# A change to a kernel

A Trainium2 kernel in raw Bass. Each change is traced through the code before it is run; then its result is given, and at the end why.

## The inputs

From the reference program:

~~~python
kernel_name = 'mk_hybrid_d2_jaxref_r8_c460b9'
~~~

The reference program's inputs, by name, type and shape:

~~~text
L0_attn_a_x: float32 [1, 2048, 256]
L0_attn_a_Wq: float32 [256, 256]
L0_attn_a_Wk: float32 [256, 256]
L0_attn_a_Wv: float32 [256, 256]
L0_attn_a_Wo: float32 [256, 256]
L0_attn_b_Wq: float32 [256, 256]
L0_attn_b_Wk: float32 [256, 256]
L0_attn_b_Wv: float32 [256, 256]
L0_attn_b_Wo: float32 [256, 256]
L0_ffn_w_gate: float32 [1024, 256]
L0_ffn_w_up: float32 [1024, 256]
L0_ffn_w_down: float32 [256, 1024]
L1_attn_a_W_attn: float32 [256, 768]
L1_attn_a_W_proj: float32 [256, 256]
L1_attn_a_lambda_q1: float32 [256]
L1_attn_a_lambda_k1: float32 [256]
L1_attn_a_lambda_q2: float32 [256]
L1_attn_a_lambda_k2: float32 [256]
L1_attn_b_Wkv: float32 [256, 64]
L1_attn_b_Wkup: float32 [64, 256]
L1_attn_b_Wvup: float32 [64, 256]
L1_attn_b_Wq: float32 [256, 256]
L1_attn_b_Wqr: float32 [256, 64]
L1_attn_b_Wkr: float32 [64, 64]
L1_attn_b_Wo: float32 [256, 256]
L1_ffn_weight: float32 [256, 256]
L1_ffn_scale: float32 [256]
~~~

## The kernel

This version passes the check below. Parts that the changes do not touch are left out, as marked.

~~~python
from contextlib import ExitStack
import numpy as np
import concourse.bass as bass
from concourse import mybir
F32 = mybir.dt.float32
BF16 = mybir.dt.bfloat16
I32 = mybir.dt.int32
ALU = mybir.AluOpType
ACT = mybir.ActivationFunctionType
AX = mybir.AxisListType
P = 128
T, D, HID = 2048, 256, 1024
H, DH = 16, 16
NB = T // P
CH = 512
NC = T // CH
BPC = CH // P
KD = D // P
HG = 4
NG = H // HG
W1 = 1024
PARTS = 3
SROWS = 6 * DH
# ... lines 24 to 29 left out
LOWEST = -3.0e38
# ... lines 31 to 34 left out
SETS = 3
RING2 = 3
class Count:
    def __init__(self, base=0):
        self.base, self.k = base, 0
# ... lines 40 to 42 left out
class Layer:
    def __init__(self, name, causal, zeros, rope, sem):
        self.name, self.causal, self.zeros, self.rope = name, causal, zeros, rope
        self.units = []
        self.chunk_last = []
        for c in range(NC):
            for sb in range(BPC * (c + 1) if causal else NB):
                self.units.append(("s", c, sb, max(0, sb - BPC * c) * P if causal else 0))
            if zeros:
                self.units += [("e", c, None, 0), ("m", c, None, 0)]
            self.chunk_last.append(len(self.units) - 1)
        self.jobs = []
        for tb in range(NB):
            end = (tb + 1) * P if causal else T
# ... lines 57 to 62 stand in the diff
        self.masked = [u for u, x in enumerate(self.units) if x[0] == "m" or (x[0] == "s" and self.diagonal(u))]
        self.mask_no = {u: HG * n for n, u in enumerate(self.masked)}
        self.n_mask = HG * len(self.masked)
        self.n_unit = len(self.units)
        self.chunk_first = [0] + [u + 1 for u in self.chunk_last[:-1]]
        self.plan()
        ring = lambda steps: sum(s[0] in ("mtr", "otr") or (s[0] == "max" and s[2] == 0) for s in steps)
        self.r_first, self.r_stage = ring(self.first), ring(self.stage)
# ... lines 71 to 73 left out
        self.chain_stage = NC * (CHAIN_NEG + CHAIN_OUT)
        s = lambda x: sem(f"{name}_{x}")
        self.stack_in = s("stack_in")
        self.max_rows_in = s("max_rows_in")
        self.rope_in = s("rope_in")
        self.slot_ready = s("slot_ready")
# ... lines 80 to 85 stand in the diff
        self.out_saved = s("out_saved")
        self.v_ready = s("v_ready")
        self.suffix_ready = s("suffix_ready")
        self.chain = s("chain")
    def diagonal(self, u):
        kind, c, sb, off = self.units[u]
# ... lines 92 to 102 stand in the diff
                chunk_end[c] = sum(x[0] for x in ones)
        total = sum(x[0] for x in ones)
# ... lines 105 to 111 stand in the diff
                twos.append((4.3 * width(k) if self.units[k][0] == "s" else 6.0, ("pv", k)))
        whole = sum(x[0] for x in twos)
        start, run = {}, 0.0
        for cost, step in twos:
            if step[0] == "score" and step[1] in self.chunk_first and step[2] == 0:
                start[self.chunk_first.index(step[1])] = run / whole
# ... lines 118 to 127 left out
        def merge(ahead):
            steps, late, run, given, at = [], [], 0.0, 0.0, 0
            for cost, step in twos:
# ... lines 131 to 140 left out
                if step[0] == "pv" and step[1] in self.chunk_last:
                    c = self.chunk_last.index(step[1])
                    steps.append(("save", c))
                    late.append((run + 6.0, ("otr", c)))
            steps += [s for _, s in ahead[at:]]
            return steps + [s for _, s in late]
# ... lines 147 to 152 stand in the diff
def build(nc, a, out):
    nc.disable_value_cache = True
    ctx = ExitStack()
    with ctx:
        def sb(name, shape, dt=F32):
            return ctx.enter_context(nc.sbuf_tensor(name, shape, dt))
        def sem(name):
            return ctx.enter_context(nc.semaphore(name))
        X = sb("X", [P, NB, D])
        HT = sb("HT", [P, NC, KD, CH])
        ON = HT[:].rearrange("p c k t -> p (c k t)").rearrange("p (b d) -> p b d", d=D)
        VALL = sb("VALL", [P, NB, D])
        VG = sb("VG", [P, NB, HG, 2 * DH])
        QF = sb("QF", [P, 2 * HG * T // 2])
        KF = sb("KF", [P, 2 * HG * T // 2])
        QS = QF[:].bitcast(BF16)
        KS = KF[:].bitcast(BF16)
        PF = sb("PF", [P, SETS * HG * CH])
        PT = PF[:].rearrange("p (u j t) -> p u j t", u=SETS, j=HG)
        WA = sb("WA", [P, 6144])
        WB = sb("WB", [P, 4096])
        WC = sb("WC", [P, 3072])
        MASKS = sb("MASKS", [P, 2, W1], BF16)
        JUNK = sb("JUNK", [P, W1], BF16)
# ... lines 177 to 192 left out
        PS = ctx.enter_context(nc.psum_tensor("PS", [P, 8 * CH], F32))
        bank = lambda b, n=CH, o=0: PS[:, b * CH + o:b * CH + o + n]
# ... lines 195 to 214 left out
        WAT = WB[:, 0:1536].rearrange("p (k n) -> p k n", k=KD)
        W1A = {"q": sq(WB, 1536), "k": sq(WB, 2048), "v": WAT[:, :, 2 * D:3 * D], "o": sq(WB, 2560)}
        FG = WC[:, 0:2048].rearrange("p (b j d) -> p b j d", b=NB, j=HG)
        W2 = {"q": sq(WC, 0), "o": sq(WC, 512)}
        WN = sq(WC, 1024)
        SCALE = WC[:, 1536:1792]
        WKV = WC[:, 1792:1920].rearrange("p (k n) -> p k n", k=KD)
        WQR = [WC[:, 1920 + 128 * i:2048 + 128 * i].rearrange("p (k n) -> p k n", k=KD) for i in range(2)]
        WKR = [WC[0:LATENT, 2176 + 64 * i:2240 + 64 * i] for i in range(2)]
# ... lines 224 to 229 stand in the diff
               "down": QF[:, 6144:8192].rearrange("p (r m) -> p r m", r=KD)}
        NATL = {x: PF[:, 512 * i:512 * (i + 1)].rearrange("p (e d) -> p e d", e=KD) for i, x in enumerate(("q", "k", "v", "o"))}
        LV = PF[:, 3072:4096].rearrange("p (i d) -> p i d", d=D)
        L0 = Layer("a", True, True, False, sem)
        L1 = Layer("b", False, False, False, sem)
# ... lines 235 to 240 stand in the diff
        w_nat_in = sem("w_nat_in")
        w0_in = sem("w0_in")
        w1_in = sem("w1_in")
        w2_in = sem("w2_in")
        lam_in = sem("lam_in")
        rope_tab_in = sem("rope_tab_in")
        const_ready = sem("const_ready")
        gp = sem("gp")
        d_ready, d_free = sem("d_ready"), sem("d_free")
        a_ready, a_free = sem("a_ready"), sem("a_free")
        tanh_ready = sem("tanh_ready")
        v_used = sem("v_used")
        norm_ready = sem("norm_ready")
        split_ready = sem("split_ready")
        parts_ready = sem("parts_ready")
        parts_out = [sem("parts_out0"), sem("parts_out1")]
        n2_ready, n2_tanh = sem("n2_ready"), sem("n2_tanh")
        lam_dots, lam_exp, lam_done = sem("lam_dots"), sem("lam_exp"), sem("lam_done")
        perm_done = sem("perm_done")
        l1w_free = sem("l1w_free")
# ... lines 261 to 277 stand in the diff
            if steps is None:
                D_COUNT[kind], A_COUNT[kind] = d_total, a_total
                continue
# ... lines 281 to 288 stand in the diff
                pending = k in HAS_NORM
        L_KEY = {"a": "A", "b": "B", "c": "C"}
        block = ctx.enter_context(nc.Block())
        STACK_DMAS = 16 * 12
        ROW_DMAS = 16 * HG
        PARTS_ORDER = [("q", 0), ("q", 1), ("k", 0), ("k", 1)]
        N_CONST = 8
        passed = {n: sem(f"passed_{n}") for n in ("sp", "pool", "dve")}
        def settled(name, engine):
            engine.sem_inc(passed[name], 1)
        @block.sync
        def _(sp):
            xv = a["x"].rearrange("o (b p) d -> p (o b) d", p=P)
            for c in range(NC):
                sp.dma_start(X[:, BPC * c:BPC * (c + 1), :], xv[:, BPC * c:BPC * (c + 1), :]).then_inc(x_ins[c], 16)
            km = lambda w: w.rearrange("(k p) n -> p k n", p=P)
            for x in ("q", "k", "v", "o"):
                sp.dma_start(W0[x], km(a["L0a_" + x])).then_inc(w0_in, 16)
            sp.dma_start(NAT["gate"], km(a["gate"])).then_inc(w_nat_in, 16)
            sp.dma_start(NAT["up"], km(a["up"])).then_inc(w_nat_in, 16)
            sp.dma_start(NAT["down"], km(a["down"])).then_inc(w_nat_in, 16)
            for x in ("q", "k", "v", "o"):
                sp.dma_start(NATL[x], km(a["L0b_" + x])).then_inc(w_nat_in, 16)
            for i, x in enumerate(("lq1", "lk1", "lq2", "lk2")):
                sp.dma_start(LV[:, i, :], a[x].partition_broadcast(P)).then_inc(lam_in, 16)
            sp.dma_start(SEL[:], a["rows"]).then_inc(lam_in, 16)
            parts = Count()
            def parts_to_dram(dst, rows):
                n = parts.next() - 1
                sp.wait_ge(parts_ready, n + 1)
                sp.dma_start(dst, STG[0:rows, n % 2, :, :]).then_inc(parts_out[n % 2], 16)
# ... lines 320 to 327 left out
            def load_stacks(L, group, parity):
                def rows(w, i):
                    x = scr[L.name, w][i, bass.ds(group * (HG * DH), HG * DH), :]
                    return x.rearrange("(j d) t -> d j t", d=DH)
                for dst, w, order in ((QS, "q", (0, 0, 0, 1, 1, 2)), (KS, "k", (0, 1, 2, 0, 1, 0))):
                    for n, i in enumerate(order):
                        x = dst[n * DH:(n + 1) * DH, bass.ds(parity * (HG * T), HG * T)]
                        sp.dma_start(x.rearrange("d (j t) -> d j t", j=HG), rows(w, i)).then_inc(L.stack_in, 16)
            def max_rows(L, parity, c, ring):
                sp.wait_ge(L.slot_free, ring)
                settled("sp", sp)
                n = PARTS * BPC
# ... lines 340 to 363 stand in the diff
                    sp.wait_ge(L.pv_done, (g + 1) * L.n_unit)
                    sp.wait_ge(L.stack_in, (g + 2) * STACK_DMAS)
                    settled("sp", sp)
# ... lines 367 to 373 stand in the diff
                    if kind == "A":
                        sp.wait_ge(L0.pv_done, NG * L0.n_unit)
                        for dst, src in ((W2["q"], km(a["L1b_q"])), (W2["o"], km(a["L1b_o"])), (WN, km(a["hyp_w"])),
                                         (SCALE, a["hyp_scale"].partition_broadcast(P)),
                                         (WKV, km(a["kv"])), (WKUP, a["kup"]), (WVUP, a["vup"])):
                            sp.dma_start(dst, src).then_inc(w2_in, 16)
                        half = ROPE // 2
                        for i in range(2):
                            for h in range(2):
                                o = half * (h if i == 0 else 1 - h)
                                dst = slice(o, o + half)
                                src = slice(half * h, half * (h + 1))
                                sp.dma_start(WQR[i][:, :, dst], km(a["qr"])[:, :, src]).then_inc(w2_in, 16)
                                sp.dma_start(WKR[i][:, dst], a["kr"][:, src]).then_inc(w2_in, 16)
                    continue
                for k, c, d0, a0 in steps:
                    if (k, c) == ("p1", 0):
                        sp.wait_ge(l1w_free, 1)
                        sp.dma_start(WAT, km(a["attn"])).then_inc(w1_in, 16)
                        sp.dma_start(W1A["o"], km(a["proj"])).then_inc(w1_in, 16)
                    if (k, c) == ("p2", 0):
                        sp.wait_ge(L1.pv_done, NG * L1.n_unit)
                        sp.dma_start(COS, a["cos"]).then_inc(rope_tab_in, 16)
# ... lines 397 to 402 stand in the diff
                        sp.dma_start(ov[:, BPC * c:BPC * (c + 1), :], X[:, BPC * c:BPC * (c + 1), :]).then_inc(out_dma, 16)
            sp.wait_ge(out_dma, 16 * NC)
        @block.gpsimd
        def _(pool):
            g_ = nc.gpsimd
# ... lines 408 to 420 left out
            constant(g_.affine_select(out=MASKS[:, 0, W1 - P:W1], in_=MASKS[:, 0, W1 - P:W1], compare_op=ALU.is_ge, fill=0.0,
                                      base=0, pattern=[[-1, P]], channel_multiplier=1))
# ... lines 423 to 436 left out
            def stage(L, g):
                chain = Count(g * (NB - 1))
                quarter = NB // 4
                for i in range(4):
                    b = slice(quarter * i, quarter * (i + 1))
                    src = VALL[:, b, bass.ds(g * (HG * DH), HG * DH)].rearrange("p b (j d) -> p b j d", d=DH)
                    g_.tensor_copy(VG[:, b, :, 0:DH], src).then_inc(L.v_ready, 1)
                for step in L.stage:
                    if step[0] != "score":
                        continue
                    _, u, j = step
                    kind, c, sb_, off = L.units[u]
# ... lines 449 to 469 left out
            for kind, steps in PROGRAM:
# ... lines 471 to 476 left out
                for k, c, d0, a0 in steps:
                    if (k, c) == ("p1", 0):
                        pool.wait_ge(w1_in, 32)
                        half = D // 2
                        for n, w in enumerate(("q", "k")):
                            for i in range(2):
                                dst = W1A[w].rearrange("p k (h i d) -> p k h i d", i=2, d=DH // 2)[:, :, :, i, :]
                                o = (2 * i + n) * half
                                src = WAT[:, :, o:o + half].rearrange("p k (h d) -> p k h d", d=DH // 2)
                                for kk in range(KD):
                                    g_.tensor_copy(dst[:, kk], src[:, kk]).then_inc(perm_done, 1)
# ... lines 488 to 494 left out
        def _(pe):
            mm = nc.tensor.matmul
            nd, na = Count(), Count()
            def d_bank():
                n = nd.next() - 1
                if n >= 4:
                    pe.wait_ge(d_free, n - 3)
                return n % 4
            def a_bank():
                n = na.next() - 1
                if n >= 4:
                    pe.wait_ge(a_free, n - 3)
                return 4 + n % 4
            def over_k(dst, left, right, n=KD):
# ... lines 509 to 514 stand in the diff
                    for k in range(KD):
                        for m0 in range(0, HID // P, 4):
                            b = a_bank()
                            for i in range(4):
                                ins = nc.tensor.transpose(bank(b, P, i * P), NAT[w][:, m0 + i, k * P:(k + 1) * P], IDF[:])
                            ins.then_inc(a_ready, 1)
                for m in range(0, HID // P, 2):
# ... lines 522 to 524 left out
                    ins.then_inc(a_ready, 1)
                for w in ("q", "k", "v", "o"):
# ... lines 527 to 529 left out
                    ins.then_inc(a_ready, 1)
            def norm_transposes(n):
                pe.wait_ge(norm_ready, n + 1)
                for k in range(KD):
# ... lines 534 to 536 left out
                    ins.then_inc(a_ready, 1)
# ... lines 538 to 543 left out
            def main(k, c, d0, a0):
                ht = lambda kk: HT[:, c, kk, :]
                blk = lambda i: slice(i * P, (i + 1) * P)
                if k not in ("o0", "o1", "o2"):
                    pe.wait_ge(a_free, HT_AT[NC * (norms.k // NC - 1) + c])
                if k in ("p0", "p1"):
                    L, W, _ = PROJ[k]
# ... lines 551 to 558 left out
                if k == "p2":
                    L, W, _ = PROJ[k]
# ... lines 561 to 567 left out
                    for e in range(KD):
                        b = d_bank()
                        mm(bank(b), WKUP[:, e * P:(e + 1) * P], CKV[:, c % 2, :], start=True, stop=True).then_inc(d_ready, 1)
                    for i in range(2):
                        b = d_bank()
                        over_k(bank(b)[0:ROPE], lambda kk: WQR[i][:, kk, :], ht).then_inc(d_ready, 1)
                    for i in range(2):
                        b = d_bank()
                        mm(bank(b)[0:ROPE], WKR[i], CKV[:, c % 2, :], start=True, stop=True).then_inc(d_ready, 1)
                    token_major(lambda kk, i: CKV[:, c % 2, blk(i)], lambda kk: WVUP, 1, a_bank, a_ready)
                if k in ("o0", "o1", "o2"):
                    for kk in range(KD):
# ... lines 580 to 582 left out
                        ins.then_inc(a_ready, 1)
                    pe.wait_ge(a_free, na.k)
                    token_major(lambda kk, i: OT[:, c % 2, kk, blk(i)], lambda kk: OUTW[k][:, kk, :], KD, d_bank, d_ready)
                if k == "ffn":
                    for m in range(HID // P):
                        for W in (WGT, WUT):
                            b = d_bank()
                            over_k(bank(b), lambda kk: W[:, kk, m * P:(m + 1) * P], ht).then_inc(d_ready, 1)
                    for h in range(BPC // 2):
                        b = d_bank()
                        for i in range(2):
                            for m in range(HID // P):
                                if h == 0 and i == 0:
                                    pe.wait_ge(d_free, d0 + 2 * m + 2)
                                ins = mm(bank(b, D, i * D), GT[:, m, blk(2 * h + i)], WDT[:, m, :], start=m == 0, stop=m == HID // P - 1)
                        ins.then_inc(d_ready, 1)
                if k == "lin":
                    for e in range(KD):
                        for w in ("v", "k", "q"):
                            b, ready = (a_bank(), a_ready) if w == "v" else (d_bank(), d_ready)
# ... lines 603 to 619 stand in the diff
                ring = Count(base)
                for step in steps:
                    if step[0] in ("mtr", "otr") or (step[0] == "max" and step[2] == 0):
                        n = ring.next()
                        if n > 2:
                            pe.wait_ge(L.slot_free, n - 2)
                        slot = (n - 1) % 2 * 2
                    if step[0] == "max":
                        _, job, x, nxt = step
                        if job == 0 and x == 0:
                            pe.wait_ge(L.stack_in, (group + nxt + 1) * STACK_DMAS)
                        max_piece(L, job, x, slot, (group + nxt) % 2 * HG * T)
                    if step[0] == "mtr":
                        pe.wait_ge(L.neg_ready, (group + step[2]) * NC + step[1] + 1)
                        dst = bank(slot).bitcast(BF16)[0:PARTS * HG * BPC, 0:P]
                        nc.tensor.transpose(dst, NM[:].rearrange("p j i n -> p (j i n)"), IDB[:]).then_inc(L.slot_ready, 1)
                    if step[0] == "otr":
                        pe.wait_ge(L.out_saved, group * NC + (step[1] + 1))
# ... lines 638 to 640 left out
                    if step[0] == "score":
                        _, u, j = step
                        kind, c, sb_, off = L.units[u]
                        off2 = group % 2 * HG * T + j * T
                        if u in L.chunk_first and j == 0:
                            pe.wait_ge(L.max_rows_in, (group * NC + c + 1) * ROW_DMAS)
                        n = L.exp_no[u] + j
                        if n >= RING2:
                            pe.wait_ge(L.exp_done, group * L.n_exp + (n - RING2 + 1))
                        q = QS[0:KROWS, off2 + c * CH + off:off2 + (c + 1) * CH]
                        dst = bank(4 + n % RING2, CH - off)
                        if kind == "e":
# ... lines 653 to 663 stand in the diff
                        kind, c, sb_, off = L.units[u]
                        first, last = u == 0 or u - 1 in L.chunk_last, u in L.chunk_last
                        if first and c == 0:
                            pe.wait_ge(L.v_ready, group * 4 + 1)
                        if kind == "s" and sb_ % 4 == 0 and c == (sb_ // 4 if L.causal else 0):
                            pe.wait_ge(L.v_ready, group * 4 + (sb_ // 4 + 1))
                        if kind == "e" and c == 0:
                            pe.wait_ge(L.suffix_ready, (group + 1) * (NB - 1))
                        if first and c > 0:
                            pe.wait_ge(L.out_saved, group * NC + c)
                        if kind == "m" or L.diagonal(u):
                            pe.wait_ge(L.mask_done, group * L.n_mask + (L.mask_no[u] + HG))
                        else:
                            pe.wait_ge(L.exp_done, group * L.n_exp + (L.exp_no[u] + HG))
                        pieces = [(off, CH)] if kind == "s" else [(i * P, (i + 1) * P) for i in range(BPC)]
                        for i, (t0, t1) in enumerate(pieces):
                            for j in range(HG):
                                V = VG[:, sb_, j, :] if kind == "s" else (FG if kind == "e" else VG)[:, BPC * c + i, j, :]
                                ins = mm(PS[32 * j:32 * j + 2 * DH, 7 * CH + t0:7 * CH + t1], V, PT[:, u % SETS, j, t0:t1],
                                         start=first, stop=last, tile_position=(0, 32 * j), skip_group_check=True)
                        ins.then_inc(L.pv_done, 1)
            def attention(L):
# ... lines 686 to 693 stand in the diff
                g = NG - 1
                attention_steps(L, L.last, g, g * L.r_stage + L.r_first)
                pe.wait_ge(L.slot_free, NG * L.r_stage)
                pe.wait_ge(L.out_saved, NG * NC)
            pe.wait_ge(const_ready, 1)
            weight_transposes()
# ... lines 700 to 716 left out
        def _(act):
# ... lines 718 to 720 left out
            def take(dst, src_of, scale=1.0, rows=P):
                n = na.next() - 1
                act.wait_ge(a_ready, n + 1)
                src = src_of(4 + n % 4)
                if scale == 1.0:
                    return sc.copy(dst, src)
                return sc.mul(dst, src, scale)
            def weight_copies():
                for w in (WGT, WUT):
                    for k in range(KD):
                        for m in range(2):
                            take(w[:, k, m * CH:(m + 1) * CH], bank).then_inc(a_free, 1)
                for m in range(4):
                    take(WDT[:, 2 * m:2 * m + 2, :], lambda b: bank(b).rearrange("p (m d) -> p m d", d=D)).then_inc(a_free, 1)
                for w in ("q", "k", "v", "o"):
                    take(WL[w], lambda b: bank(b).rearrange("p (k e) -> p k e", k=KD)).then_inc(a_free, 1)
            def main(k, c, d0, a0):
                if k == "lin":
                    for e in range(KD):
# ... lines 740 to 742 left out
                        take(VS[:, n % 2, :], bank).then_inc(a_free, 1)
                if k in ("o0", "o1", "o2"):
                    for kk in range(KD):
                        take(OT[:, c % 2, kk, :], bank, 1.0 - LAMBDA_INIT if k == "o1" else 1.0).then_inc(a_free, 1)
                if k == "p2":
                    take(CKV[:, c % 2, :], lambda b: bank(b)[0:LATENT]).then_inc(a_free, 1)
                if k in ("p0", "p1", "p2"):
                    for h in range(2):
                        b0 = BPC * c + 2 * h
                        take(VALL[:, b0:b0 + 2, :], lambda b: bank(b).rearrange("p (b d) -> p b d", d=D)).then_inc(a_free, 1)
                if k == "ffn":
                    for m in range(HID // P):
                        n = c_tanh.next()
                        act.wait_ge(d_ready, d0 + 2 * m + 1)
                        if n > 2:
# ... lines 758 to 763 stand in the diff
            def norm_copies(c):
                for k in range(KD):
                    take(HT[:, c, k, :], bank).then_inc(a_free, 1)
            gates = []
            weight_copies()
            act.wait_ge(lam_dots, 1)
            sc.activation(LAM[:, 2:4], LAM[:, 4:6], ACT.Exp).then_inc(lam_exp, 1)
# ... lines 771 to 782 stand in the diff
                                    act.wait_ge(L.mask_done, g * L.n_mask + (L.mask_no[u - SETS + 1] + HG))
                                sc.activation(PT[:, u % SETS, j, off:CH], bank(4 + n % RING2, CH - off), ACT.Exp).then_inc(L.exp_done, 1)
                    continue
                pending = None
                for k, c, d0, a0 in steps:
                    main(k, c, d0, a0)
# ... lines 789 to 792 left out
        def _(dve):
# ... lines 794 to 802 left out
            def bank_in():
                n = nd.next() - 1
                dve.wait_ge(d_ready, n + 1)
                return n % 4
# ... lines 807 to 841 left out
            def main(k, c, d0, a0):
                if k in PROJ:
                    L, W, scale = PROJ[k]
# ... lines 845 to 858 left out
                    if L.rope:
# ... lines 860 to 862 left out
                        for w in "qk":
# ... lines 864 to 869 left out
                            dve.wait_ge(d_free, nd.k)
# ... lines 871 to 874 left out
                if k == "ffn":
                    for m in range(HID // P):
# ... lines 877 to 879 left out
                        v.scalar_tensor_tensor(out=TA[:, n % 2, :], in0=TH[:, n % 2, :], scalar=1.0, in1=bank(bg),
                                               op0=ALU.add, op1=ALU.mult).then_inc(d_free, 1)
                        dve.wait_ge(d_free, nd.k)
                        bu = bank_in()
                        v.scalar_tensor_tensor(out=GT[:, m, :], in0=TA[:, n % 2, :], scalar=0.5, in1=bank(bu),
                                               op0=ALU.mult, op1=ALU.mult).then_inc(d_free, 1)
                    residual(c)
                if k == "lin":
                    for e in range(KD):
                        b = bank_in()
                        n = KD * c + e + 1
                        dve.wait_ge(a_free, a0 + e + 1)
                        v.tensor_tensor(TA[:, n % 2, :], bank(b), VS[:, n % 2, :], ALU.mult).then_inc(d_free, 1)
                        dve.wait_ge(d_free, nd.k)
# ... lines 894 to 897 left out
                        dve.wait_ge(v_used, n)
                        b = bank_in()
                        ins = v.scalar_tensor_tensor(out=VH[:, e, :], in0=bank(b), scalar=float(D) ** 0.5 / T, in1=CUM[:, c % 2, e, :],
                                                     op0=ALU.mult, op1=ALU.mult)
                        ins.then_inc(d_free, 1)
# ... lines 903 to 908 stand in the diff
                    for h in range(2):
                        b = bank_in()
                        v.tensor_tensor(Y2[:, 2 * h:2 * h + 2, :], bank(b).rearrange("p (b d) -> p b d", d=D),
                                        SCALE.unsqueeze(1).to_broadcast([P, 2, D]), ALU.mult).then_inc(d_free, 1)
                    dve.wait_ge(d_free, nd.k)
                    link(*[v.tensor_tensor_reduce(out=JUNK[:, i * D:(i + 1) * D], in0=Y2[:, i, :], in1=Y2[:, i, :], scale=1.0, scalar=0.0,
# ... lines 915 to 938 left out
            def attention_steps(L, steps, group, base, chain_base):
                ring, chain = Count(base), Count(chain_base)
# ... lines 941 to 943 left out
                for step in steps:
                    if step[0] in ("mtr", "otr") or (step[0] == "max" and step[2] == 0):
                        n = ring.next()
                        slot = (n - 1) % 2 * 2
                        if step[0] != "max":
                            dve.wait_ge(L.slot_ready, n)
                    if step[0] == "max" and (step[2] + 1) * CH >= L.jobs[step[1]][4]:
                        j, tb, i, s0, w, diag = L.jobs[step[1]]
# ... lines 952 to 958 stand in the diff
                            ins = v.tensor_tensor_reduce(out=JUNK[:, 0:w], in0=src, in1=MASKS[:, 0 if L.zeros else 1, W1 - w:W1],
                                                         scale=1.0, scalar=low, op0=ALU.mult if L.zeros else ALU.add, op1=ALU.max,
                                                         accum_out=dst)
# ... lines 962 to 967 stand in the diff
                        clink(v.tensor_tensor(MX[:, 0], MP[:, 0, c], MP[:, 1, c], ALU.max))
                        clink(v.tensor_scalar(NM[:, :, 0], MX[:, 0], -1.0, None, ALU.mult))
                        clink(v.scalar_tensor_tensor(out=MX[:, 1], in0=MX[:, 0], scalar=-1.0, in1=NM[:, :, 0],
                                                     op0=ALU.mult, op1=ALU.subtract))
                        clink(v.tensor_copy(NM[:, :, 1], MX[:, 1]))
                        v.tensor_tensor(NM[:, :, 2], MX[:, 1], NM[:, :, 1], ALU.subtract).then_inc(L.neg_ready, 1)
                    if step[0] == "mtr":
# ... lines 975 to 978 left out
                        v.tensor_copy(MR[0:rows, :], bank(slot).bitcast(BF16)[0:rows, 0:P]).then_inc(L.slot_free, 1)
                    if step[0] == "save":
                        dve.wait_ge(L.pv_done, group * L.n_unit + (L.chunk_last[step[1]] + 1))
                        v.tensor_copy(OS[:], bank(7)).then_inc(L.out_saved, 1)
                    if step[0] == "otr":
                        src = bank(slot).rearrange("p (b j d) -> p b j d", b=BPC, j=HG)
# ... lines 985 to 987 left out
                        dst = ON[:, b0:b0 + BPC, f:f + HG * DH].rearrange("p b (j d) -> p b j d", d=DH)
                        v.tensor_tensor(dst, src[:, :, :, 0:DH], RZ[:].unsqueeze(3).to_broadcast([P, BPC, HG, DH]), ALU.mult)\
                            .then_inc(L.slot_free, 1)
            def lambdas():
# ... lines 992 to 995 left out
                dve.wait_ge(lam_exp, 1)
                link(v.tensor_tensor(LAM[:, 6:7], LAM[:, 2:3], LAM[:, 3:4], ALU.subtract))
                link(v.tensor_scalar(LAM[:, 6:7], LAM[:, 6:7], LAMBDA_INIT, -DIFF_SCALE, ALU.add, ALU.mult))
                link(v.tensor_scalar(LAM[:, 7:8], SEL[:, 0:1], DIFF_SCALE, None, ALU.mult))
                v.scalar_tensor_tensor(out=QSC[:], in0=SEL[:, 1:2], scalar=LAM[:, 6:7], in1=LAM[:, 7:8], op0=ALU.mult,
# ... lines 1001 to 1006 stand in the diff
                g = NG - 1
                attention_steps(L, L.last, g, g * L.r_stage + L.r_first, g * L.chain_stage + L.chain_first)
            dve.wait_ge(const_ready, N_CONST)
            lambdas()
            for kind, steps in PROGRAM:
                if steps is None:
# ... lines 1013 to 1046 left out
~~~

## The check

Each version is built for the chip and then run in the instruction-level simulator with its race detector on. The run must end, and the outputs must be finite and agree with the reference within bounds. A version can fail by a data race, a semaphore race, a deadlock, NaN or inf, wrong values, a read of memory that it has not written, or a refusal by the build. The simulator fills memory that was never written with NaN and refuses most reads of bytes that still belong to an earlier tile.

## Change 1, to the kernel above

~~~diff
--- before.py
+++ after.py
@@ -57,6 +57,9 @@
             for i, s0 in enumerate(range(0, end, W1)):
                 w = min(W1, end - s0)
                 self.jobs += [(j, tb, i, s0, w, causal and s0 + w == end) for j in range(HG)]
+        self.tiles = [(tb, i, s0, w) for j, tb, i, s0, w, _ in self.jobs if j == 0] if rope else []
+        full = [u for u, x in enumerate(self.units) if x[0] == "s" and x[3] == 0 and x[2] < BPC * x[1]]
+        self.added = {full[len(full) * (2 * n + 1) // (2 * KEPT)]: n for n in range(KEPT)} if rope else {}
         self.exps = [u for u, x in enumerate(self.units) if x[0] != "m"]
         self.exp_no = {u: HG * n for n, u in enumerate(self.exps)}
         self.n_exp = HG * len(self.exps)
@@ -80,6 +83,7 @@
         self.slot_free = s("slot_free")
         self.neg_ready = s("neg_ready")
         self.score_ready = s("score_ready")
+        self.rope_added = s("rope_added")
         self.exp_done = s("exp_done")
         self.mask_done = s("mask_done")
         self.pv_done = s("pv_done")
@@ -92,11 +96,10 @@
         return self.causal and kind == "s" and sb >= BPC * c
     def plan(self):
         width = lambda u: (CH - self.units[u][3]) / CH
-        rope = 4 if self.rope else 1
         ones, chunk_end = [], {}
         for n, (j, tb, i, s0, w, diag) in enumerate(self.jobs):
             for x in range(0, w, CH):
-                ones.append((rope * min(CH, w - x) / CH, ("max", n, x // CH)))
+                ones.append((min(CH, w - x) / CH, ("max", n, x // CH)))
             if n + 1 == len(self.jobs) or self.jobs[n + 1][1] // BPC > tb // BPC:
                 c = tb // BPC
                 ones += [(0.5, ("neg", c)), (4.0, ("mtr", c))]
@@ -105,7 +108,7 @@
         twos = []
         for u in range(self.n_unit + LAG):
             if u < self.n_unit and self.units[u][0] != "m":
-                r = rope if self.units[u][0] == "s" else 1
+                r = 4 if self.rope and u not in self.added else 1
                 twos += [(r * width(u), ("score", u, j)) for j in range(HG)]
             if u >= LAG:
                 k = u - LAG
@@ -147,6 +150,9 @@
         rest = [(x, s + (0,)) for x, s in ones[n_lead:]]
         self.stage = merge(rest + [(x, s + (1,)) for x, s in ones[:n_lead]])
         self.last = merge(rest)
+KEPT = 8
+AR_RING = 3
+AR_OUT = 4
 MARGIN = 0.04
 CHAIN_NEG = 4
 CHAIN_OUT = 1
@@ -224,6 +230,9 @@
         WKUP = WC[0:LATENT, 2304:2560]
         WVUP = WC[0:LATENT, 2560:2816]
         RS = WA[:, 0:5120].bitcast(BF16).rearrange("p (i t) -> p i t", t=T)
+        AR = [WA[:, 5120:6144], WC[:, 1792:2816], MASKS[:].rearrange("p i s -> p (i s)").bitcast(F32)]
+        ARK = WB[:, 0:KEPT * CH].rearrange("p (n t) -> p n t", n=KEPT)
+        ARS = PF[:, 0:AR_OUT * W1].rearrange("p (n s) -> p n s", n=AR_OUT)
         ROPE_Q, ROPE_K = (0, 1, 2), (3, 3, 4)
         NAT = {"gate": QF[:, 0:2048].rearrange("p (m d) -> p m d", d=D),
                "up": QF[:, 2048:4096].rearrange("p (m d) -> p m d", d=D),
@@ -235,6 +244,7 @@
         L2 = Layer("c", True, False, True, sem)
         scr = {(L.name, w): nc.dram_tensor(f"parts_{L.name}_{w}", (PARTS, D, T), BF16, kind="Internal").ap()
                for L in (L0, L1, L2) for w in "qk"}
+        scr_ar = nc.dram_tensor("rope_scores", (NB, P, T), F32, kind="Internal").ap()
         scr_r = {w: nc.dram_tensor(f"rope_parts_{w}", (PARTS, ROPE, T), BF16, kind="Internal").ap() for w in "qk"}
         x_in = sem("x_in")
         x_ins = [x_in] + [sem(f"x_in{c}") for c in range(1, NC)]
@@ -261,17 +271,20 @@
         out_dma = sem("out_dma")
         vc = sem("vc")
         x_done = sem("x_done")
+        ar_out = [sem(f"ar_out{i}") for i in range(AR_OUT)]
+        ar_in = [sem(f"ar_in{i}") for i in range(AR_RING)]
         att = {"A": L0, "B": L1, "C": L2}
         def each(*kinds):
             return [(k, c) for k in kinds for c in range(NC)]
         PROGRAM = [("in", each("in", "p0")), ("A", None), ("", each("o0", "ffn", "lin", "ffn", "p1")), ("B", None),
-                   ("", each("o1", "hyp", "p2")), ("C", None), ("", each("o2", "hypout"))]
+                   ("", each("o1", "hyp", "p2", "ar")), ("C", None), ("", each("o2", "hypout"))]
         HAS_NORM = {"in", "o0", "ffn", "lin", "o1", "hyp", "o2"}
         OUTW = {"o0": W0["o"], "o1": W1A["o"], "o2": W2["o"], "lin": WL["o"]}
         PROJ = {"p0": (L0, W0, T ** -0.5), "p1": (L1, W1A, None), "p2": (L2, W2, (DH + ROPE) ** -0.5)}
         N_TRANSPOSED = 16
         BANKS = {"in": (0, 0), "p0": (4, 2), "p1": (4, 2), "p2": (8, 3), "o0": (2, 2), "o1": (2, 2), "o2": (2, 2),
                  "ffn": (18, 0), "lin": (6, 2), "hyp": (2, 0), "hypout": (2, 0)}
+        ar_banks = lambda c: (BPC * (c + 1), sum(L2.units[u][1] == c for u in L2.added))
         D_COUNT, A_COUNT, HT_AT = {}, {}, []
         d_total, a_total = 0, N_TRANSPOSED
         for kind, steps in PROGRAM:
@@ -281,8 +294,9 @@
             pending = False
             for i, (k, c) in enumerate(steps):
                 steps[i] = (k, c, d_total, a_total)
-                d_total += BANKS[k][0]
-                a_total += BANKS[k][1]
+                d_banks, a_banks = ar_banks(c) if k == "ar" else BANKS[k]
+                d_total += d_banks
+                a_total += a_banks
                 if pending:
                     a_total += KD
                     HT_AT.append(a_total)
@@ -340,24 +354,49 @@
                 for j in range(HG):
                     dst = QS[MROW:KROWS, bass.ds(parity * (HG * T) + (j * T + c * CH), CH)]
                     sp.dma_start(dst.rearrange("i (n t) -> i n t", t=P), MR[j * n:(j + 1) * n, :]).then_inc(L.max_rows_in, 16)
-            def rows_of(L, steps, group, base):
+            def ar_load(L, n):
+                tb, i, s0, w = L.tiles[n]
+                sp.dma_start(AR[n % AR_RING][:, 0:w], scr_ar[tb, :, s0:s0 + w]).then_inc(ar_in[n % AR_RING], 16)
+            def rows_of(L, steps, group, base, more=True):
                 ring = 0
                 for step in steps:
                     if step[0] in ("mtr", "otr") or (step[0] == "max" and step[2] == 0):
                         ring += 1
                     if step[0] == "mtr":
                         max_rows(L, (group + step[2]) & 1, step[1], base + ring)
-            def attention(L):
+                    if L.rope and step[0] == "max" and L.jobs[step[1]][0] == HG - 1 and (step[2] + 1) * CH >= L.jobs[step[1]][4]:
+                        n = step[1] // HG + AR_RING
+                        if more or n < len(L.tiles):
+                            sp.wait_ge(L.slot_free, base + ring)
+                            settled("sp", sp)
+                            ar_load(L, n % len(L.tiles))
+            def parts_in_dram():
                 for i in range(2):
                     sp.wait_ge(parts_out[i], 16 * ((parts.k + 1 - i) // 2))
-                load_stacks(L, 0, 0)
-                if L.rope:
+            def rope_tiles(L, c, d0):
+                if c == 0:
+                    parts_in_dram()
                     rq, rk = scr_r["q"], scr_r["k"]
                     for i, (top, bottom) in enumerate(((rq[0], rq[0]), (rq[1], rq[1]), (rq[0], rq[2]), (rk[0], rk[1]), (rk[2], rk[0]))):
                         sp.dma_start(RS[0:ROPE, i, :], top).then_inc(L.rope_in, 16)
                         sp.dma_start(RS[ROPE:P, i, :], bottom).then_inc(L.rope_in, 16)
+                    load_stacks(L, 0, 0)
+                for n, (tb, i, s0, w) in enumerate(L.tiles):
+                    if tb // BPC == c:
+                        d0 += (w + CH - 1) // CH
+                        sp.wait_ge(d_free, d0)
+                        sp.dma_start(scr_ar[tb, :, s0:s0 + w], ARS[:, n % AR_OUT, 0:w]).then_inc(ar_out[n % AR_OUT], 16)
+            def attention(L):
+                if not L.rope:
+                    parts_in_dram()
+                    load_stacks(L, 0, 0)
                 sp.wait_ge(L.stack_in, STACK_DMAS)
                 load_stacks(L, 1, 1)
+                if L.rope:
+                    for i in range(AR_OUT):
+                        sp.wait_ge(ar_out[i], 16 * len(L.tiles[i::AR_OUT]))
+                    for n in range(AR_RING):
+                        ar_load(L, n)
                 rows_of(L, L.first, 0, 0)
                 with sp.Fori(0, NG - 2) as g:
                     rows_of(L, L.stage, g, g * L.r_stage + L.r_first)
@@ -367,7 +406,7 @@
                     load_stacks(L, g + 2, g & 1)
                 g = NG - 2
                 rows_of(L, L.stage, g, g * L.r_stage + L.r_first)
-                rows_of(L, L.last, g + 1, (g + 1) * L.r_stage + L.r_first)
+                rows_of(L, L.last, g + 1, (g + 1) * L.r_stage + L.r_first, more=False)
             for kind, steps in PROGRAM:
                 if steps is None:
                     attention(att[kind])
@@ -397,6 +436,8 @@
                         sp.dma_start(SIN, a["sin"]).then_inc(rope_tab_in, 16)
                     if k in PROJ:
                         project(k, c)
+                    if k == "ar":
+                        rope_tiles(L2, c, d0)
                     if k == "hypout":
                         sp.wait_ge(x_done, c + 1)
                         ov = out.rearrange("o (b p) d -> p (o b) d", p=P)
@@ -509,6 +550,10 @@
                 for k in range(n):
                     ins = mm(dst, left(k), right(k), start=k == 0, stop=k == n - 1)
                 return ins
+            def rope_product(dst, left, l0, m, right, r0, n, start=True):
+                for r in range(3):
+                    ins = mm(dst, RS[:, left[r], l0:l0 + m], RS[:, right[r], r0:r0 + n], start=start and r == 0, stop=r == 2)
+                return ins
             def weight_transposes():
                 pe.wait_ge(w_nat_in, 16 * 7)
                 for w in ("gate", "up"):
@@ -603,17 +648,25 @@
                             over_k(bank(b), lambda kk: WL[w][:, kk, e * P:(e + 1) * P], ht).then_inc(ready, 1)
                     pe.wait_ge(d_free, d0 + 2 * KD)
                     token_major(lambda kk, i: VH[:, kk, blk(i)], lambda kk: OUTW[k][:, kk, :], KD, d_bank, d_ready)
+                if k == "ar":
+                    if c == 0:
+                        pe.wait_ge(L2.rope_in, 16 * 10)
+                    for tb, i, s0, w in L2.tiles:
+                        if tb // BPC != c:
+                            continue
+                        for x in range(s0, s0 + w, CH):
+                            b, width = d_bank(), min(CH, s0 + w - x)
+                            rope_product(bank(b, width), ROPE_Q, tb * P, P, ROPE_K, x, width).then_inc(d_ready, 1)
+                    for u in L2.added:
+                        if L2.units[u][1] == c:
+                            rope_product(bank(a_bank()), ROPE_K, L2.units[u][2] * P, P, ROPE_Q, c * CH, CH).then_inc(a_ready, 1)
                 if k in ("hyp", "hypout"):
                     token_major(lambda kk, i: HT[:, c, kk, blk(i)], lambda kk: WN[:, kk, :], KD, d_bank, d_ready)
             def max_piece(L, n, x, slot, off):
                 j, tb, i, s0, w, diag = L.jobs[n]
                 s0, width = s0 + x * CH, min(CH, w - x * CH)
                 ins = mm(bank(slot + x, width), QS[0:SROWS, off + j * T + tb * P:off + j * T + (tb + 1) * P],
-                         KS[0:SROWS, off + j * T + s0:off + j * T + s0 + width], start=True, stop=not L.rope)
-                if L.rope:
-                    for r in range(3):
-                        ins = mm(bank(slot + x, width), RS[:, ROPE_Q[r], tb * P:(tb + 1) * P],
-                                 RS[:, ROPE_K[r], s0:s0 + width], start=False, stop=r == 2)
+                         KS[0:SROWS, off + j * T + s0:off + j * T + s0 + width], start=True, stop=True)
                 if (x + 1) * CH >= w:
                     ins.then_inc(L.slot_ready, 1)
             def attention_steps(L, steps, group, base):
@@ -653,11 +706,10 @@
                             ins = mm(dst, ONESEL[0:KROWS, :], q, start=True, stop=True)
                         else:
                             k = KS[0:KROWS, off2 + sb_ * P:off2 + (sb_ + 1) * P]
-                            ins = mm(dst, k, q, start=True, stop=not L.rope)
-                            if L.rope:
-                                for r in range(3):
-                                    ins = mm(dst, RS[:, ROPE_K[r], sb_ * P:(sb_ + 1) * P],
-                                             RS[:, ROPE_Q[r], c * CH + off:(c + 1) * CH], start=False, stop=r == 2)
+                            rope = L.rope and u not in L.added
+                            ins = mm(dst, k, q, start=True, stop=not rope)
+                            if rope:
+                                ins = rope_product(dst, ROPE_K, sb_ * P, P, ROPE_Q, c * CH + off, CH - off, start=False)
                         ins.then_inc(L.score_ready, 1)
                     if step[0] == "pv":
                         u = step[1]
@@ -686,8 +738,6 @@
                 pe.wait_ge(d_free, D_COUNT[L_KEY[L.name]])
                 pe.wait_ge(a_free, A_COUNT[L_KEY[L.name]])
                 pe.wait_ge(const_ready, N_CONST)
-                if L.rope:
-                    pe.wait_ge(L.rope_in, 16 * 10)
                 attention_steps(L, L.first, 0, 0)
                 for g in range(NG - 1):
                     attention_steps(L, L.stage, g, g * L.r_stage + L.r_first)
@@ -758,6 +808,10 @@
                             act.wait_ge(d_free, gates[n - 3])
                         gates.append(d0 + 2 * m + 1)
                         sc.activation(TH[:, n % 2, :], bank((d0 + 2 * m) % 4), ACT.Tanh, scale=0.5).then_inc(tanh_ready, 1)
+                if k == "ar":
+                    for u, n in L2.added.items():
+                        if L2.units[u][1] == c:
+                            take(ARK[:, n, :], bank).then_inc(a_free, 1)
                 if k in ("hyp", "hypout"):
                     act.wait_ge(n2_ready, c_n2.next())
                     sc.activation(NW[:, 5, :], NW[:, 4, :], ACT.Tanh).then_inc(n2_tanh, 1)
@@ -771,12 +825,18 @@
             for kind, steps in PROGRAM:
                 if steps is None:
                     L = att[kind]
+                    if L.rope:
+                        for i in range(AR_OUT):
+                            act.wait_ge(ar_out[i], 16 * len(L.tiles[i::AR_OUT]))
                     with act.Fori(0, NG) as g:
                         for u in L.exps:
                             for j in range(HG):
                                 n = L.exp_no[u] + j
                                 off = L.units[u][3]
-                                act.wait_ge(L.score_ready, g * L.n_exp + (n + 1))
+                                if u in L.added:
+                                    act.wait_ge(L.rope_added, g * (HG * len(L.added)) + (HG * L.added[u] + j + 1))
+                                else:
+                                    act.wait_ge(L.score_ready, g * L.n_exp + (n + 1))
                                 if j == 0 and u >= SETS:
                                     act.wait_ge(L.pv_done, g * L.n_unit + (u - SETS + 1))
                                 if j == 0 and u >= SETS and L.units[u - SETS][0] == "e":
@@ -903,6 +963,20 @@
                     residual(c)
                     if c == NC - 1:
                         v.tensor_copy(NW[:, 6, 0:1], ONE[:]).then_inc(l1w_free, 1)
+                if k == "ar":
+                    for n, (tb, i, s0, w) in enumerate(L2.tiles):
+                        if tb // BPC != c:
+                            continue
+                        if n >= AR_OUT:
+                            dve.wait_ge(ar_out[n % AR_OUT], 16 * (n // AR_OUT))
+                        for x in range(0, w, CH):
+                            b, width = bank_in(), min(CH, w - x)
+                            dst, src = ARS[:, n % AR_OUT, x:x + width], bank(b, width)
+                            if s0 + x + width == (tb + 1) * P:
+                                ins = v.tensor_tensor(dst, src, MASKS[:, 1, W1 - width:W1], ALU.add)
+                            else:
+                                ins = v.tensor_copy(dst, src)
+                            ins.then_inc(d_free, 1)
                 if k in ("hyp", "hypout"):
                     if (k, c) == ("hyp", 0):
                         dve.wait_ge(w2_in, 16 * 15)
@@ -952,7 +1026,15 @@
                         dve.wait_ge(L.slot_ready, n)
                         src = PS[:, slot * CH:slot * CH + w]
                         dst = MP[:, i, tb // BPC, j, tb % BPC:tb % BPC + 1]
-                        if diag:
+                        if L.rope:
+                            if n > 1:
+                                dve.wait_ge(L.slot_free, n - 1)
+                            a = step[1] // HG
+                            if j == 0:
+                                dve.wait_ge(ar_in[a % AR_RING], 16 * ((group + step[3]) * (len(L.tiles) // AR_RING) + a // AR_RING + 1))
+                            ins = v.tensor_tensor_reduce(out=JUNK[:, 0:w], in0=src, in1=AR[a % AR_RING][:, 0:w], scale=1.0,
+                                                         scalar=LOWEST, op0=ALU.add, op1=ALU.max, accum_out=dst)
+                        elif diag:
                             if n > 1:
                                 dve.wait_ge(L.slot_free, n - 1)
                             low = 0.0 if L.zeros and tb < NB - 1 else LOWEST
@@ -962,6 +1044,12 @@
                         else:
                             ins = v.reduce_max(dst, src, AX.X)
                         ins.then_inc(L.slot_free, 1)
+                    if step[0] == "score" and step[1] in L.added:
+                        _, u, j = step
+                        n = L.exp_no[u] + j
+                        dve.wait_ge(L.score_ready, group * L.n_exp + n + 1)
+                        b = bank(4 + n % RING2)
+                        v.tensor_tensor(b, b, ARK[:, L.added[u], :], ALU.add).then_inc(L.rope_added, 1)
                     if step[0] == "neg":
                         c = step[1]
                         dve.wait_ge(L.slot_free, base + ring.k)
@@ -1001,6 +1089,8 @@
                                        op1=ALU.add).then_inc(lam_done, 1)
             def attention(L):
                 link(v.memset(MP[:], LOWEST))
+                if L.rope:
+                    dve.wait_ge(a_free, A_COUNT[L_KEY[L.name]])
                 attention_steps(L, L.first, 0, 0, 0)
                 for g in range(NG - 1):
                     attention_steps(L, L.stage, g, g * L.r_stage + L.r_first, g * L.chain_stage + L.chain_first)
~~~

### Trace

1. Diff, in order.
- Layer: new `tiles`, `added`, sem `rope_added`.
- plan: max cost drops its factor 4; scores in `added` cost 1.
- Constants KEPT=8, AR_RING=3, AR_OUT=4.
- Buffers: AR[0]=WA[5120:6144], AR[1]=WC[1792:2816], AR[2]=MASKS as F32, ARK=WB[0:4096], ARS=PF[0:4096]; DRAM `scr_ar`; sems `ar_out`×4, `ar_in`×3.
- PROGRAM gains "ar" after "p2", with `ar_banks`.
- SP: `ar_load`, loads in `rows_of`, `parts_in_dram`, `rope_tiles`.
- PE: `rope_product`, "ar" body, shorter max and score groups, rope_in wait moved.
- ACT: ARK takes, `ar_out` waits, `rope_added` wait.
- DVE: ARS copies, max with AR, in-place PSUM add, wait on a_free.

2. Shapes. L2 is causal, zeros False, rope True. tb 0..7 give one tile each and tb 8..15 two, so `tiles` has 24 entries. 24/3=8 loads per AR slot per group, and `L.tiles[i::4]` has 6. Full units with sb<4c: 4+8+12=24. Indices 24(2n+1)//16 are 1,4,7,10,13,16,19,22, distinct, so `added` has 8 in unit order: one in c=1, three in c=2, four in c=3. None is diagonal and all have off 0.

3. Does `ar_banks` match? Chunk c has four tb, each covering (tb+1)*128 columns, or c+1 pieces of 512. tb=8: 1024 gives 2, 128 gives 1, total 3=c+1. That is 4(c+1) d banks, and the DVE makes one d_free per piece. The a banks are 0,1,3,4, each taken once by ACT. PE, DVE and ACT counts agree. "ar" follows p2, so no norm is pending.

4. "ar", first trip. SP at c=0 waits parts_out, issues ten rope_in DMAs (160) and `load_stacks(L,0,0)`. PE waits `16 * 10`, and SP passes nothing that needs PE's ar work first. RS is 5*2048 bf16 = 5120 fp32 columns, disjoint from AR[0]. The old code loaded RS and the stacks after the same parts_out wait, so moving them exposes no earlier reader.

5. ARS ring. n=0..3 are written freely; n=4 waits ar_out[0]≥16, n=23 waits ar_out[3]≥80, five stores. SP waits `d_free` at d0 plus cumulative pieces before each store, so all pieces of that tile are written. A store on a slot is issued only after the DVE saw the preceding one, so no two share a semaphore in flight. The Trainium skill's DMA page says only the full 16 means landed; every wait is such a multiple. Circular wait? Tile n needs store n-4, which needs tile n-4 only.

6. Diagonal piece: the test `s0 + x + width == (tb + 1) * P`. tb=0: width 128, mask last 128 columns. tb=7: x=0 ends at 512, copied; x=512 ends at 1024, masked. tb=15: the s0=1024 tile masks only its last piece. Mask 1 additive is what the old `ALU.add` branch used. Fp32 PSUM plus bf16 SBUF into fp32 SBUF is legal on VectorE, with a single PSUM input.

7. Is MASKS still wanted when AR[2] overwrites it? SP waits all ar_out (96 each) before `ar_load` n=2, and these stores follow every masked DVE add. In attention C all max jobs take the `L.rope` branch, which does not read MASKS. Pool's mask code (449-469) is left out; P is held [key, query], while the constant in MASKS 0 keeps partition ≥ column, the opposite orientation. Nothing printed shows a late read.

8. WC[1792:2816] holds WKV, WQR, WKR, WKUP, WVUP: 1792, 1920, 2048, 2176, 2240, 2304, 2560 up to 2816. All are p2 operands; PE issues ar later and matmuls complete in program order, so ar_out covers them. SCALE and WN lie below 1792 and survive for hypout. WB: W1A["o"] is last used in o1, before; ACT's take follows a_ready from a later matmul. o2 uses W2 in WC[512:1024]. Other tenants of WA's tail and WB's tail sit in left-out lines.

9. PF: ACT writes PT in attention, after waiting every ar_out at 96. ARS WAR is closed. FG belongs to L0 only.

10. AR loads. Slots 0,1,2 are preloaded. After tile t's j=3 job SP waits `slot_free` at base+ring, then loads t+3 into slot (t+3)%3, the one just read. At t=23 with more, n=26, tile 2, slot 2: 26%3=2 and 2%3=2. DVE waits 16*((group+nxt)*8 + a//3 + 1): group 0 tile 0 gives 16; group 1 tile 0 gives 144, the ninth load. Group 3 tile 23 waits 512; loads total 3+96-3=96, 32 per slot. `more=False` stops at n=24. Jobs j=1..3 follow on the same engine after the j=0 wait.

11. Does the lead split break this? Lead, rest, next lead run tiles cyclically even if the cut falls inside a tile. The hidden merge lines set pacing; cost changes alter placement, not the printed order of each list.

12. SP at the loop end waits pv_done (g+1)*n_unit. Stage g's tiles, lead included, were fed by loads issued earlier, so DVE and PE finish without SP moving. No cycle.

13. Max values: PS[:, slot*CH : +w] plus AR[0:w], reduced from LOWEST. The matmul no longer adds rope, and now ends with `stop=True`. The result is the same max. JUNK reuse waits `slot_free` n-1 for every job.

14. Added score: PE writes bank 4+n%3, start=True stop=True, then score_ready; DVE waits group*n_exp+n+1 and adds ARK in place; ACT waits g*32+4*added+j+1 (first 1, last 128). PE reuses the bank after exp_done, which follows rope_added. PE and ACT do not touch that bank meanwhile, so no collision. ARK is K-left, Q-right, c*CH for 512 columns, matching the score orientation; DVE waits A_COUNT["C"] first.

15. Could DVE's new score wait deadlock? PE reaches score n using DVE steps earlier in the same list (slot_free, out_saved) and exp n-3, whose rope_added came from an earlier DVE step. DVE's earlier waits on PE need only PE steps before it. SP's max_rows and ar_load waits are in list order too. No cycle.

16. Semaphores: ten more; 14 per layer before plus a few dozen stay well under 256. SBUF gains nothing, as all new names are views. Removed PE rope_in wait: PE already waited in ar.

17. Weighing: no printed line yields a fault. The riskiest access is `ar_load` into AR[2] over MASKS, and the recurring slot reload; `sp.wait_ge(ar_out[i], ...)` and `sp.wait_ge(L.slot_free, base + ring)` close them. Residual risk is hidden tenants and merge lines. A pass is expected.

Verdict before the run: it passes the check (chance of passing: 77 in 100).

### Result

The version failed with a data race.

~~~text
PsumBankConflict: PSUM bank conflict (core 0): DVE READ(PS) and the earlier PE WRITE(PS) both use PSUM bank 1, partitions 0-31, and nothing orders them: the earlier instruction is PE instruction #7473 and engine DVE is only synchronized with PE instructions through #7468.
Prior Instruction I-15221 :  PE Matmult out=[dt.float32@PS_set+512:[[4096, 128], [1, 256]]] in=[dt.bfloat16@KF_set+5632:[[16384, 96], [1, 256]], dt.bfloat16@QF_set+5760:[[16384, 96], [1, 128]]] start_tensor_calc=True stop_tensor_calc=True tile_size=(128, 128) tile_position=(0, 0)  update:S[c_slot_ready]++1
Current Instruction I-30106 : DVE TENSOR_TENSOR_REDUCE_ADD_MAX wait:S[c_slot_free]>=50 out=[dt.bfloat16@JUNK_set:[[1024, 128], [1, 768]], dt.float32@MP_set+121:[[128, 128], [1, 1]]] in=[dt.float32@PS_set:[[4096, 128], [1, 768]], dt.float32@WC_set+1792:[[3072, 128], [1, 768]], -300000000000000000000000000000000000000, 1] isa_opcode=174 verify=True op_name=TENSOR_TENSOR_REDUCE_ADD_MAX rd1_en=True subdim=0 shape=CustomDveShape.TTSS imm2=0.0 row=3 perf_max=0 stateful=False 
~~~

## Trying a fix

The DVE's max job reads PS banks 0 and 1 (768 columns), and nothing orders that read after PE Matmult #7473, which writes the second piece in bank 1. The matmul offsets 5760 and 5632 give job j=2, tb=13, s0=1024, x=1. The DVE sets `n = ring.next()` only at x=0, but uses it at the last piece in `dve.wait_ge(L.slot_ready, n)` and `dve.wait_ge(L.slot_free, n - 1)`. The change adds a DVE score branch that also assigns `n = L.exp_no[u] + j`. With a score between the two pieces, the ring number is lost. The printed `c_slot_free` >= 50 means n=51: added unit 12 has `exp_no` 48, plus j=3. So `slot_ready` was also awaited at 51, too early a count. The repair must keep the ring number across a score. The PE computes `slot` at once, so its own reuse of `n` is harmless. Renaming the new branch's variable suffices.

~~~diff
--- before.py
+++ after.py
@@ -1047,7 +1047,7 @@
                     if step[0] == "score" and step[1] in L.added:
                         _, u, j = step
-                        n = L.exp_no[u] + j
-                        dve.wait_ge(L.score_ready, group * L.n_exp + n + 1)
-                        b = bank(4 + n % RING2)
+                        e = L.exp_no[u] + j
+                        dve.wait_ge(L.score_ready, group * L.n_exp + e + 1)
+                        b = bank(4 + e % RING2)
                         v.tensor_tensor(b, b, ARK[:, L.added[u], :], ALU.add).then_inc(L.rope_added, 1)
                     if step[0] == "neg":
~~~

With `e` holding the score number, `n` keeps the job's ring number until its last piece, so the `slot_ready` wait covers Matmult #7473 and the `slot_free` wait covers the preceding job's use of JUNK. No semaphore count, buffer or order changes. A correct, later wait could expose a cycle, but the PE reaches both pieces through DVE steps already passed. Later groups and their reuse of the AR slots have not yet been run, and left-out merge lines remain a risk. Chance of passing: 85 in 100.

The patched version passed the check.

The pass bears out the rename: it restores the intended waits and adds none. No run was made on a chip. Two phrases are too wide. "sets `n = ring.next()` only at x=0" holds among `max` steps, since `mtr` and `otr` steps set it as well. "No semaphore count, buffer or order changes" is false of the awaited `slot_ready` and `slot_free` counts, which return to the job's ring number.

## Why change 1 failed

The deciding rule follows from the code: a wait must cover the completion of the matmul that produced the bytes read. Before the change no printed score branch on the DVE assigned `n`, so the count set at piece 0 reached the last piece. The Trainium skill's PSUM page adds that a TensorE write and a VectorE read on one bank × quadrant at once raise `PSUM_COLLISION` with wrong data, so a chip is exposed too (not run).

The trace in hindsight. Step 13 went wrong: "JUNK reuse waits `slot_free` n-1 for every job" assumed that `n` still held the ring number, and it never examined `dve.wait_ge(L.slot_ready, n)` for a job of two pieces. Step 14 worked out the added score's value of n without asking who else reads that name.

Following one job with w=768 through `step[2]` 0, an added score, then `step[2]` 1 would have shown it, since `merge` puts max steps among the scores. Step 15's "No cycle" rested on the same assumption, so that proof does not hold for the failing version; the patched version ended without a deadlock. The counts in steps 2, 3, 5, 10 and 16 recount correctly. Step 17's claim that no printed line yields a fault was false.

To carry over. When a change adds a branch to a step loop, list each name it assigns and check whether another branch set it in an earlier iteration and reads it later, above all a semaphore count carried between pieces of one job.
